# A change to a kernel

A Trainium2 kernel in Tile for eight cores. Each change is traced through the code before it is run; then its result is given, and at the end why.

## The inputs

From the reference program:

~~~python
kernel_name = 'mk_adj_resnorm_d4_adj_r2_e2d566'
~~~

The reference program's inputs, by name, type and shape, before any split over the cores:

~~~text
x: bfloat16 [4096, 128]
adj: bfloat16 [4096, 4096]
L0_gnn_W_in: bfloat16 [128, 128]
L0_gnn_W_out: bfloat16 [128, 128]
L1_gnn_t: bfloat16 [1]
L1_gnn_alpha: bfloat16 [1]
L1_gnn_W: bfloat16 [128, 128]
L1_gnn_b: bfloat16 [128]
L2_gnn_W0: bfloat16 [3, 128, 128]
L2_gnn_b0: bfloat16 [128]
L2_gnn_W1: bfloat16 [3, 128, 128]
L2_gnn_b1: bfloat16 [128]
L3_gnn_beta1: bfloat16 [1]
L3_gnn_beta2: bfloat16 [1]
~~~

## The kernel

This version passes the check below.

~~~python
import heapq
from concourse import mybir
import concourse.bass as bass
from concourse.masks import make_identity
F32 = mybir.dt.float32
BF = mybir.dt.bfloat16
OP = mybir.AluOpType
ACT = mybir.ActivationFunctionType
AX = mybir.AxisListType
NC = 8
N = 4096
R = N // NC
H = 128
NT = R // 128
EPS = 1e-5
SHIFT = 20.0
BETA_MAX = 18.0
PIECE = 0.53
LAND = 1.8
CHUNK = 1.59
FIRST = 1.75
RS_AT = 2.2
def input_shard_spec():
    return {"adj": (("core_a", "core_b", "hbm"), None)}
def kernel(tc, ins, outs):
    nc = tc.nc
    with tc.sbuf_pool(name="persist", bufs=1) as sb, tc.sbuf_pool(name="work", bufs=4) as wk, \
            tc.psum_pool(name="psum", bufs=1) as ps:
        _body(tc, nc, ins, outs, sb, wk, ps)
class Line:
    def __init__(self):
        self.now, self.n, self.heap, self.free = 0.0, 0, [], {}
    def push(self, gen, at, rank=1, want=None, n=None, base=0.0):
        if n is None:
            self.n += 1
            n = self.n
        heapq.heappush(self.heap, (at, rank + base, n, gen, want, base))
    def add(self, gen, after=0.0, base=0.0):
        self.push(gen, self.now + after, base=base)
    def run(self):
        while self.heap:
            self.now, rank, n, gen, want, base = heapq.heappop(self.heap)
            if want:
                free = self.free.get(want[0], 0.0)
                if free > self.now + 1e-6:
                    self.push(gen, free, rank - base, want, n, base)
                    continue
                self.free[want[0]] = self.now + want[1]
            try:
                step = next(gen)
            except StopIteration:
                continue
            if isinstance(step, tuple):
                self.push(gen, self.now, step[2], step[:2], base=base)
            else:
                self.push(gen, self.now + step, base=base)
def on(engine, hop):
    def run(us, issue, wait=True, rank=0):
        yield (engine, us, rank)
        issue()
        if wait:
            yield us + hop
    return run
V, S, T, G = on("V", 0.14), on("S", 0.16), on("T", 0.17), on("G", 0.22)
def _body(tc, nc, ins, outs, sb, wk, ps):
    ps2 = tc.psum_pool(name="psum_small", bufs=1)
    psq = ps2.__enter__()
    adj, x = ins["adj"], ins["x"]
    ve, ac, pe, gp = nc.vector, nc.scalar, nc.tensor, nc.gpsimd
    def acc(name, dt=F32, w=512):
        return ps.tile([128, w], dt, name=name, tag="acc", bufs=4)
    def pq_(name, dt=F32, w=512):
        return psq.tile([128, w], dt, name=name, tag="pq", bufs=3)
    def tp_(name, dt=BF, w=512):
        return psq.tile([128, w], dt, name=name, tag="tp", bufs=1)
    A2 = [sb.tile([128, 2, NT, R], BF, name=f"A{q}") for q in range(NT)]
    A = [A2[c // 2][:, c % 2] for c in range(NC)]
    AT = sb.tile([128, NT, NC, R], BF, name="AT")
    X0 = sb.tile([128, NC, NT, H], BF, name="X0")
    xo = sb.tile([128, NT, H], BF, name="xo")
    ident = sb.tile([128, 128], BF, name="ident")
    make_identity(nc, ident[:])
    Win = sb.tile([128, H], BF, name="Win")
    for c in range(NC):
        rows = adj[:, c * R:(c + 1) * R].rearrange("(p t) j -> p t j", t=NT)
        if c == 0:
            for u in range(NT):
                nc.sync.dma_start(out=A[0][:, u, :], in_=rows[:, u, :])
            pid = nc.scalar.partition_id()
            nc.scalar.dma_start(out=xo[:], in_=x[bass.ds(pid * R, R), :].rearrange("(p t) f -> p t f", t=NT))
            nc.scalar.dma_start(out=Win[:], in_=ins["L0_gnn_W_in"][:, :])
        else:
            nc.sync.dma_start(out=A[c], in_=rows)
    sc = sb.tile([128, 3], BF, name="sc")
    for i, nm in enumerate(["L1_gnn_alpha", "L3_gnn_beta1", "L3_gnn_beta2"]):
        nc.sync.dma_start(out=sc[:, i:i + 1], in_=ins[nm][:].unsqueeze(0).to_broadcast([128, 1]))
    def wload(name, ap):
        w = sb.tile([128, H], BF, name=name)
        nc.sync.dma_start(out=w[:], in_=ap)
        return w
    Wout = wload("Wout", ins["L0_gnn_W_out"][:, :])
    W1n = wload("W1n", ins["L1_gnn_W"][:, :])
    b1bc = wload("b1bc", ins["L1_gnn_b"][:].unsqueeze(0).to_broadcast([128, H]))
    Wc = [[wload(f"Wc{l}{k}", ins[f"L2_gnn_W{l}"][k, :, :]) for k in range(3)] for l in range(2)]
    cb = []
    for l in range(2):
        t = sb.tile([128, H], BF, name=f"cb{l}")
        gp.memset(t[:], 0.0)
        nc.sync.dma_start(out=t[0:1, :], in_=ins[f"L2_gnn_b{l}"][:].unsqueeze(0))
        cb.append(t)
    ones = sb.tile([128, 128], BF, name="ones")
    gp.memset(ones[:], 1.0)
    mhalf = sb.tile([128, 2], F32, name="mhalf")
    gp.memset(mhalf[:], -0.5)
    def gbuf(name):
        return [sb.tile([128, NC, 258], BF, name=f"{name}{q}") for q in range(NT)]
    ga, gb_, gc = (gbuf(n) for n in ("ga", "gb", "gc"))
    G1, G2, GT, GH, GT2 = ([g[:, :, 0:H] for g in l] for l in (ga, gb_, gc, ga, gb_))
    GA = [[g[:] for g in l] for l in (gc, ga)]
    FO = [g[:, :, 0:2 * H].rearrange("p c (t f) -> p c t f", t=2) for g in gb_[:2]]
    PA = sb.tile([128, NC, R], BF, name="PA")
    RA = sb.tile([128, NC, R], BF, name="RA")
    PS = sb.tile([128, NC, 8], BF, name="PS")
    RS = sb.tile([128, NC, 8], BF, name="RS")
    XT = sb.tile([128, NT, 128], BF, name="XT")
    XW = sb.tile([128, NT, H], BF, name="XW")
    XN = [sb.tile([128, NT, 258], BF, name=f"XN{l}") for l in range(2)]
    XB = [sb.tile([128, NT, 128], BF, name=f"XB{l}") for l in range(2)]
    epsrow = sb.tile([128, 2], F32, name="epsrow")
    gp.memset(epsrow[:, 0:1], 0.0)
    gp.memset(epsrow[:, 1:2], EPS)
    for l in range(2):
        gp.memset(XN[l][:, :, 256:258], 1.0)
    nsem = 3 + 4 * 10
    with tc.collective(replica_groups=[list(range(NC))],
                       shared_outs=[g[:] for g in ga + gb_ + gc + [RA, RS, X0]], sems=nsem) as cc:
        semi = iter(cc.sems)
        link = [cc, semi]
        line = Line()
        arrive = {}
        def send(dst, src, key=None):
            if key is not None:
                arrive[key] = line.now + LAND
            cc, semi = link
            s = next(semi)
            inc = cc.remote_dma_broadcast_einops(dst, src, remote_sem=s, repeat="R p f -> S p R f")
            cc.wait_inc(s, inc, acquire=[dst])
        scf = sb.tile([128, 3], F32, name="scf")
        alpha = scf[:, 0:1]
        om_alpha = sb.tile([128, 1], F32, name="om_alpha")
        bh = sb.tile([128, 1], F32, name="bh")
        spare = sb.tile([128, 1], F32, name="spare")
        rs = sb.tile([128, NT, 6], F32, name="rs")
        asum = sb.tile([128, NT, R], F32, name="asum")
        E = mybir.EngineType
        order = tc.manual_schedule(engines={E.PE, E.DVE, E.Activation, E.Pool})
        order.__enter__()
        if True:
            warm = acc("warm")
            ac.activation(spare[:], mhalf[:, 0:1], ACT.Sqrt, scale=-1.0)
            for _ in range(8):
                pe.matmul(warm[:, 0:128], lhsT=ident[:], rhs=ident[:], start=True, stop=True)
            def swap(dst, src):
                t = next(semi)
                n = cc.remote_dma_broadcast_einops(dst[:], src[:], remote_sem=t, rearrange="R p S f -> S p R f")
                cc.wait_inc(t, n, acquire=[dst[:]])
            def x_turned():
                p = pq_("xt", BF)
                for u in range(NT):
                    pe.transpose(p[:, u * 128:(u + 1) * 128], xo[:, u, :], ident[:])
                ac.activation(XT[:], p[:].rearrange("p (t f) -> p t f", t=NT), ACT.Copy)
            def x_times_w():
                p = acc("xw")
                for u in range(NT):
                    pe.matmul(p[:, u * 128:(u + 1) * 128], lhsT=XT[:, u, :], rhs=Win[:], start=True, stop=True)
                ac.activation(XW[:], p[:].rearrange("p (t f) -> p t f", t=NT), ACT.Copy)
            def gather_xw():
                dst = X0[:].rearrange("p c t f -> p c (t f)")
                k = next(semi)
                n = cc.remote_dma_broadcast_einops(dst, XW[:].rearrange("p t f -> p (t f)"), remote_sem=k,
                                                   repeat="R p f -> S p R f")
                cc.wait_inc(k, n, acquire=[X0[:]])
            def column_side(c):
                pp = acc(f"pp{c}")
                for it in range(NT):
                    pe.matmul(pp[:], lhsT=xo[:, it, :], rhs=A[c][:, it, :], start=it == 0, stop=it == NT - 1)
                ac.activation(PA[:, c, 0:R], pp[:], ACT.Copy)
                if c == 4:
                    gather_xw()
                if 4 <= c <= 5:
                    gp.tensor_tensor(asum[:], A[3] if c == 4 else asum[:], A[c], op=OP.add)
                if c == NC - 1:
                    swap(RA, PA)
            pend = [(d, t) for d in (0, 1, 2, 6, 7, None) for t in range(NT)]
            dve = [1.0]
            def arrival(d):
                return 15.4 if d is None else FIRST * (d > 0) + CHUNK * d
            def row_sums(until):
                while pend and dve[0] + 0.3 <= until and max(arrival(pend[0][0]), dve[0]) + 0.3 <= until:
                    d, t = pend.pop(0)
                    dve[0] = max(arrival(d), dve[0]) + 0.34
                    junk = wk.tile([128, R], BF, name="junk", bufs=2)
                    k = 3 if d is None else d if d < 3 else d - 2
                    if d is None and t >= 2:
                        ac.activation(junk[:], asum[:, t, :], ACT.Copy, accum_out=rs[:, t, k:k + 1])
                        continue
                    ve.tensor_scalar(junk[:], (asum if d is None else A[d])[:, t, :], 1.0, None, op0=OP.mult,
                                     op1=OP.add, accum_out=rs[:, t, k:k + 1])
            def transposes(c, at):
                pts = [(tp_ if (2 * c + u) % 4 == 3 else pq_)(f"pt{c}_{u}", BF, 2 * R) for u in range(2)]
                steps = [(t, it) for it in range(NT) for t in range(NT)] if c == 0 else \
                    [(t, it) for t in range(NT) for it in range(NT)]
                for t, it in steps:
                    o = (t % 2) * R + it * 128
                    pe.transpose(pts[t // 2][:, o:o + 128], A[c][:, it, t:R:NT], ident[:])
                for t in range(NT):
                    src = pts[t // 2][:, (t % 2) * R:(t % 2 + 1) * R]
                    csl = PS[:, c, 2 * t:2 * t + 2].bitcast(F32)
                    if t % 2:
                        ac.activation(AT[:, t, c, :], src, ACT.Copy, accum_out=csl)
                    else:
                        row_sums(at + 0.27 * t + 0.4)
                        dve[0] = max(dve[0], at + 0.27 * t + 0.4) + 0.34
                        ve.tensor_scalar(AT[:, t, c, :], src, 1.0, None, op0=OP.mult, op1=OP.add, accum_out=csl)
                if c == NC - 1:
                    swap(RS, PS)
            clock, cols, turned = 2.0, 1, 1
            transposes(0, 0.5)
            column_side(0)
            x_turned()
            clock += 1.35
            while turned < NC:
                if cols < NC and clock >= CHUNK * cols + FIRST:
                    column_side(cols)
                    cols += 1
                elif turned < cols:
                    transposes(turned, clock)
                    turned += 1
                    if turned == 2:
                        x_times_w()
                else:
                    clock += 0.1
                    continue
                clock += 0.86 if clock < 4.8 else 1.05
                if turned == NC - 1:
                    ve.tensor_copy(out=scf[:], in_=sc[:])
                    ve.tensor_scalar(om_alpha[:], scf[:, 0:1], -1.0, 1.0, op0=OP.mult, op1=OP.add)
                    ve.tensor_scalar(bh[:], scf[:, 1:2], float(H) ** -0.5, None, op0=OP.mult)
            row_sums(999.0)
            line.free = {"V": dve[0] - clock + 0.4, "S": 1.5}
            yps = {}
            def l0_mm(it, c):
                if it not in yps:
                    yps[it] = acc(f"yp{it}")
                for q in range(NT):
                    pe.matmul(yps[it][:, 0:128], lhsT=AT[:, q, c, it * 128:(it + 1) * 128], rhs=X0[:, c, q, :],
                              start=(q, c) == (0, 0), stop=(q, c) == (NT - 1, NC - 1))
        dd, rr = (sb.tile([128, 2 * NT], F32, name=n) for n in ("dd", "rr"))
        inv1, od = (sb.tile([128, NT], F32, name=n) for n in ("inv1", "od"))
        deg, rrow, rcol = dd[:, 0:NT], rr[:, 0:NT], rr[:, NT:]
        def ln_stats(v, mv, rank=0):
            st = wk.tile([128, 6], F32, name="st")
            yield from V(0.2, lambda: ve.bn_stats(st[:], v), True, rank)
            yield from V(0.08, lambda: ve.bn_aggr(mv, st[:]), True, rank)
        def layernorm(v, dst, rank=0):
            mv = wk.tile([128, 2], F32, name="mv")
            yield from ln_stats(v, mv[:], rank)
            va = wk.tile([128, 1], F32, name="va")
            rstd = wk.tile([128, 1], F32, name="rstd")
            if rank:
                yield from V(0.07, lambda: ve.tensor_scalar(va[:], mv[:, 1:2], EPS, None, op0=OP.add), True, rank)
                yield from G(0.51, lambda: gp.tensor_tensor(rstd[:], va[:], mhalf[:, 0:1], op=OP.pow))
                yield from G(0.77, lambda: gp.tensor_scalar(dst, v, mv[:, 0:1], rstd[:], op0=OP.subtract, op1=OP.mult))
            else:
                yield from S(0.1, lambda: ac.activation(va[:], mv[:, 1:2], ACT.Sqrt, bias=EPS))
                yield from V(0.07, lambda: ve.reciprocal(rstd[:], va[:]))
                yield from V(0.26, lambda: ve.tensor_scalar(dst, v, mv[:, 0:1], rstd[:], op0=OP.subtract, op1=OP.mult))
        def load_table(fn):
            yield from S(1.5, lambda: ac.activation(spare[:], mhalf[:, 0:1], fn, scale=-1.0), False)
        def transposed(dst, src, scale=None):
            p = tp_("tp", BF, 128)[:, 0:128]
            yield from T(0.07, lambda: pe.transpose(p, src, ident[:]))
            kw = {} if scale is None else {"scale": scale}
            yield from S(0.2, lambda: ac.activation(dst, p, ACT.Copy, **kw))
        X1 = sb.tile([128, NT, H], BF, name="X1")
        X1T = sb.tile([128, NT, 128], BF, name="X1T")
        W1T = sb.tile([128, H], BF, name="W1T")
        big = sb.tile([1, 2], F32, name="big")
        flag = sb.tile([1, 1], mybir.dt.int32, name="flag")
        half = [asum[:, 2 * u:2 * u + 2, :] for u in range(2)]
        yo = XT[:].rearrange("p t f -> p (t f)")
        w0 = sb.tile([128, NT, H], F32, name="w0")
        ready = set()
        def small():
            yield 14.0
            z = wk.tile([128, NT], F32, name="zo")
            u = wk.tile([128, NT], F32, name="uo")
            for op in (lambda: ve.tensor_scalar(od[:], deg, alpha, om_alpha[:], op0=OP.mult, op1=OP.add),
                       lambda: ve.tensor_scalar(z[:], od[:], 0.0, None, op0=OP.is_equal),
                       lambda: ve.tensor_tensor(u[:], od[:], z[:], op=OP.add),
                       lambda: ve.reciprocal(inv1[:], u[:]),
                       lambda: ve.tensor_scalar(z[:], z[:], -1.0, 1.0, op0=OP.mult, op1=OP.add),
                       lambda: ve.tensor_tensor(inv1[:], inv1[:], z[:], op=OP.mult)):
                yield from V(0.08, op)
            yield 10.0
            for op in (lambda: ve.tensor_scalar(big[:], scf[0:1, 1:3], -1.0, None, op0=OP.mult),
                       lambda: ve.tensor_tensor(big[:], big[:], scf[0:1, 1:3], op=OP.max),
                       lambda: ve.tensor_tensor(big[:, 0:1], big[:, 0:1], big[:, 1:2], op=OP.max),
                       lambda: ve.tensor_scalar(flag[:], big[:, 0:1], BETA_MAX, None, op0=OP.is_gt)):
                yield from V(0.08, op)
        def out_side():
            yield RS_AT
            v3 = [RA[:, 2 * k:2 * k + 2, :] for k in range(4)]
            yield from G(2.1, lambda: gp.tensor_tensor(half[1], v3[2], v3[3], op=OP.add), False)
            yield from V(1.1, lambda: ve.tensor_tensor(half[0], v3[0], v3[1], op=OP.add), False)
            yield from V(0.1, lambda: ve.tensor_reduce(deg, rs[:], axis=AX.X, op=OP.add), False)
            yield from V(0.1, lambda: ve.tensor_reduce(dd[:, NT:], RS[:].bitcast(F32).rearrange("p r t -> p t r"),
                                                       axis=AX.X, op=OP.add))
            z, u = (wk.tile([128, 2 * NT], F32, name=n) for n in ("zd", "ud"))
            yield from V(0.07, lambda: ve.tensor_scalar(z[:], dd[:], 0.0, None, op0=OP.is_le))
            yield from V(0.08, lambda: ve.scalar_tensor_tensor(u[:], dd[:], 0.0, z[:], op0=OP.max, op1=OP.add))
            yield from V(0.12, lambda: ve.reciprocal(rr[:], u[:]))
            yield from V(1.1, lambda: ve.tensor_tensor(half[0], half[0], half[1], op=OP.add))
            yield from V(0.55, lambda: ve.tensor_tensor(yo, half[0][:, 0, :], half[0][:, 1, :], op=OP.add))
            for it in range(NT):
                p2 = pq_("p2")[:, 0:128]
                yield from T(0.07, lambda: pe.matmul(p2, lhsT=yo[:, it:R:NT], rhs=Wout[:], start=True, stop=True), False)
                line.add(out_add(it, p2), 0.24)
        def out_add(it, p2):
            yield from V(0.26, lambda: ve.scalar_tensor_tensor(w0[:, it, :], p2, rcol[:, it:it + 1], xo[:, it, :],
                                                               op0=OP.mult, op1=OP.add))
            ready.add(it)
        def l0_main():
            line.add(small())
            line.add(out_side())
            for it in range(NT):
                for c in range(NC):
                    yield from T(PIECE / 2, lambda: l0_mm(it, c), False, 1)
                if it == 1:
                    line.add(transposed(W1T[:], W1n[:]))
                line.add(l0_tail(it, yps[it]), PIECE / 2 + 0.17, 0.1 * it)
            yield from main()
        def l0_tail(it, yp):
            while it not in ready:
                yield 0.05
            v2 = wk.tile([128, H], F32, name="v2")
            yield from V(0.26, lambda: ve.scalar_tensor_tensor(v2[:], yp[:, 0:128], rrow[:, it:it + 1], w0[:, it, :],
                                                               op0=OP.mult, op1=OP.add))
            yield from layernorm(v2[:], X1[:, it, :])
            send(G1[it], X1[:, it, :], ("G1", it))
            yield from transposed(X1T[:, it, :], X1[:, it, :], om_alpha[:])
        def prod(G, key, tag, feat_major, emit, pre=None):
            p = [acc(f"{tag}{it}") for it in range(NT)]
            todo = {it: list(range(NT)) for it in range(NT)}
            while todo:
                pick = [(it, q) for it in todo for q in todo[it] if line.now >= arrive.get((key, q), 1e9)]
                if not pick:
                    yield 0.05
                    continue
                it, q = pick[0]
                first, last = len(todo[it]) == NT, len(todo[it]) == 1
                todo[it].remove(q)
                def some(cs):
                    for c in cs:
                        a = AT[:, q, c, it * 128:(it + 1) * 128]
                        g = G[q][:, c, :]
                        pe.matmul(p[it][:, 0:128], lhsT=g if feat_major else a, rhs=a if feat_major else g,
                                  start=first and c == 0, stop=last and c == NC - 1)
                for c in range(0, NC, 4):
                    yield from T(PIECE / 2, lambda: some(range(c, c + 4)), False, 1)
                if last:
                    del todo[it]
                    line.add(emit(it, p[it], p[it][:, 128:256]), PIECE / 2 + 0.17)
                    if pre:
                        yield from T(0.14, lambda: pre(it, p[it][:, 128:256]), False, 0)
                else:
                    yield PIECE / 2 - 0.1
        X2 = sb.tile([128, NT, H], BF, name="X2")
        X2T = sb.tile([128, NT, 128], BF, name="X2T")
        def pre1(it, pq):
            pe.matmul(pq, lhsT=X1T[:, it, :], rhs=W1T[:], start=True, stop=False)
        def emit1(it, p, pq):
            y = wk.tile([128, 128], BF, name="y1")
            yield from S(0.25, lambda: ac.activation(y[:], p[:, 0:128], ACT.Copy, scale=alpha))
            yield from T(0.07, lambda: pe.matmul(pq, lhsT=y[:], rhs=W1T[:], start=False, stop=True))
            v = wk.tile([128, H], F32, name="v0")
            yield from V(0.26, lambda: ve.scalar_tensor_tensor(v[:], pq, inv1[:, it:it + 1], b1bc[:],
                                                               op0=OP.mult, op1=OP.add))
            v2 = wk.tile([128, H], F32, name="v2")
            yield from V(0.2, lambda: ve.scalar_tensor_tensor(v2[:], v[:], 0.0, X1[:, it, :], op0=OP.max, op1=OP.add))
            yield from layernorm(v2[:], X2[:, it, :])
            send(G2[it], X2[:, it, :], ("G2", it))
            yield from transposed(X2T[:, it, :], X2[:, it, :])
        Hh = sb.tile([128, NT, H], BF, name="Hh")
        HhT = sb.tile([128, NT, 128], BF, name="HhT")
        turned, exped = [], set()
        def cheb(l, Gin, kin, Gt, kt, xT, tail):
            T1 = sb.tile([128, NT, H], BF, name=f"T1_{l}")
            T1T = sb.tile([128, NT, 128], BF, name=f"T1T_{l}")
            def emit_a(it, p, _):
                yield from V(0.26, lambda: ve.tensor_copy(out=T1[:, it, :], in_=p[:, 0:128]))
                send(Gt[it], T1[:, it, :], (kt, it))
                yield from transposed(T1T[:, it, :], T1[:, it, :])
                turned.append(it)
            def pre_b(it, pq):
                pe.matmul(pq, lhsT=ones[:], rhs=cb[l][:], start=True, stop=False)
                pe.matmul(pq, lhsT=xT[:, it, :], rhs=Wc[l][0][:], start=False, stop=False)
                pe.matmul(pq, lhsT=T1T[:, it, :], rhs=Wc[l][1][:], start=False, stop=False)
            def emit_b(it, p, pq):
                t2 = wk.tile([128, 128], BF, name="t2")
                yield from V(0.26, lambda: ve.scalar_tensor_tensor(t2[:], p[:, 0:128], 2.0, xT[:, it, :],
                                                                   op0=OP.mult, op1=OP.subtract))
                yield from T(0.07, lambda: pe.matmul(pq, lhsT=t2[:], rhs=Wc[l][2][:], start=False, stop=True))
                line.add(elu_exp(it, pq, e := wk.tile([128, H], F32, name="ee")), 0.0, 0.1 * it)
                yield from tail(it, pq, e, p)
            def elu_exp(it, pq, e):
                m = wk.tile([128, H], F32, name="em")
                yield from S(0.25, lambda: ac.activation(m[:], pq, ACT.Relu, scale=-1.0), False)
                yield 0.4
                yield from S(0.2, lambda: ac.activation(e[:], m[:], ACT.Exp, scale=-1.0))
                exped.add((l, it))
            yield from prod(Gin, kin, f"ca{l}_", False, emit_a)
            yield from prod(Gt, kt, f"cb{l}_", True, emit_b, pre_b)
        def tail_h(it, pq, e, p):
            r = wk.tile([128, H], F32, name="er")
            yield from V(0.26, lambda: ve.tensor_scalar(r[:], pq, 0.0, -1.0, op0=OP.max, op1=OP.add))
            while (0, it) not in exped:
                yield 0.05
            yield from V(0.25, lambda: ve.tensor_tensor(Hh[:, it, :], e[:], r[:], op=OP.add))
            send(GH[it], Hh[:, it, :], ("GH", it))
            yield from transposed(HhT[:, it, :], Hh[:, it, :])
        mine = {}
        def attn_send(l, it, xn, bank):
            p = bank[:, 256:320].bitcast(BF)
            yield from T(0.07, lambda: pe.transpose(p, xn, ident[:]))
            if l == 0:
                yield from S(0.2, lambda: ac.activation(XN[l][:, it, 0:128], p, ACT.Copy, scale=float(H) ** -0.5), False)
            else:
                yield from V(0.2, lambda: ve.tensor_copy(out=XN[l][:, it, 0:128], in_=p))
            if l == 0:
                yield from S(0.2, lambda: ac.activation(XB[l][:, it, :], p, ACT.Copy, scale=bh[:]), False)
            else:
                yield from V(0.17, lambda: ve.tensor_scalar(XB[l][:, it, :], XN[l][:, it, 0:128], scf[:, 2:3], None,
                                                            op0=OP.mult), False)
            send(GA[l][it][:, :, 0:128], XN[l][:, it, 0:128], (f"GA{l}", it))
            mine[l, it] = line.now + 0.3
        def tail_x3(it, pq, e, p):
            r = wk.tile([128, H], F32, name="er")
            yield from V(0.26, lambda: ve.scalar_tensor_tensor(r[:], pq, 0.0, X2[:, it, :], op0=OP.max, op1=OP.add), False)
            while (1, it) not in exped:
                yield 0.05
            v = wk.tile([128, H], F32, name="v2")
            yield from V(0.2, lambda: ve.tensor_tensor(v[:], r[:], e[:], op=OP.add))
            mv = wk.tile([128, 2], F32, name="mv")
            yield from ln_stats(v[:], mv[:])
            ab = wk.tile([128, 2], F32, name="ab")
            yield from V(0.07, lambda: ve.scalar_tensor_tensor(ab[:], mv[:, 1:2].to_broadcast([128, 2]),
                                                               1e-24 * EPS / H, epsrow[:], op0=OP.max, op1=OP.add))
            rs2 = wk.tile([128, 2], F32, name="rs2")
            yield from G(0.51, lambda: gp.tensor_tensor(rs2[:, 0:1], ab[:, 0:1], mhalf[:, 0:1], op=OP.pow))
            line.add(x3_norm(it, v, mv, ab, rs2))
            xn = wk.tile([128, H], BF, name="xn")
            yield from V(0.26, lambda: ve.tensor_scalar(xn[:], v[:], mv[:, 0:1], rs2[:, 0:1], op0=OP.subtract,
                                                        op1=OP.mult))
            yield from attn_send(0, it, xn[:], p)
        def x3_norm(it, v, mv, ab, rs2):
            yield from G(0.51, lambda: gp.tensor_tensor(rs2[:, 1:2], ab[:, 1:2], mhalf[:, 0:1], op=OP.pow))
            yield from V(0.26, lambda: ve.tensor_scalar(XN[0][:, it, 128:256], v[:], mv[:, 0:1], rs2[:, 1:2],
                                                        op0=OP.subtract, op1=OP.mult))
            send(GA[0][it][:, :, 128:258], XN[0][:, it, 128:258], ("GV0", it))
        def masks():
            for g in range(NC):
                q, c = g // 2, 4 * (g % 2)
                for u in range(0, 4, 2):
                    yield from V(0.35, lambda: ve.tensor_scalar(
                        A[g][:, u:u + 2, :], AT[:, q, c + u:c + u + 2, :], 0.0, 1e-30, op0=OP.is_gt, op1=OP.max),
                        False, 2)
                    yield 1.1
        def main():
            yield from prod(G1, "G1", "a1_", True, emit1, pre1)
            line.add(load_table(ACT.Exp), 3.8)
            line.add(masks(), 2.0)
            yield from cheb(0, G2, "G2", GT, "T1", X2T, tail_h)
            yield from cheb(1, GH, "GH", GT2, "T2", HhT, tail_x3)
            yield from attn((tail_a, tail_b))
        X4 = sb.tile([128, NT, H], BF, name="X4")
        scores = {}
        def score_bank():
            if not scores:
                ps2.__exit__(None, None, None)
                scores["ctx"] = tc.psum_pool(name="psum_scores", bufs=1, reuse_waits="tile")
                scores["pool"] = scores["ctx"].__enter__()
            return scores["pool"]
        def attn(tails):
            po, Ps, done = {}, {}, {}
            todo = [(l, it, q) for l in range(2) for it in range(NT) for q in range(NT)]
            total, groups = len(todo), []
            count = {}
            def score(s_, cs, l, it, q):
                for c in cs:
                    pe.matmul(s_[:, c, :], lhsT=GA[l][q][:, c, 0:128], rhs=XB[l][:, it, :], start=True, stop=True)
                return s_
            def soft(n, s_):
                l, it, q = groups[n]
                e = wk.tile([128, NC, 128], BF, name="e", bufs=3)
                P = wk.tile([128, NC, 128], BF, name="P", bufs=4)
                parts = 2 if n >= total - 2 else 1
                for u in range(parts):
                    k = slice(NC // parts * u, NC // parts * (u + 1))
                    yield from S(0.905 if parts == 1 else 0.48, lambda: ac.activation(
                        e[:, k, :], s_[:, k, :], ACT.Exp, bias=-SHIFT), False, 1)
                    if u == parts - 1:
                        done[n] = line.now + 0.95 / parts
                    yield 1.05 if parts == 1 else 0.63
                    b = slice(u, u + 1) if parts == 2 else slice(0, 2)
                    four = [t[:].rearrange("p (b k) i -> p b k i", b=2)[:, b] for t in (P, e)]
                    yield from V(0.61 / parts, lambda: ve.tensor_tensor(
                        four[0], four[1], A2[q][:, b, :, 128 * it:128 * (it + 1)], op=OP.min), u == parts - 1)
                Ps[n] = P
                if n == total - 1:
                    line.add(load_table(ACT.Sqrt))
            def pv(n, cs):
                l, it, q = groups[n]
                k = count[l, it] = count.get((l, it), 0) + (0 in cs)
                if k == 1 and 0 in cs:
                    po[l, it] = acc(f"po{l}_{it}")
                for c in cs:
                    pe.matmul(po[l, it][:, 0:129], lhsT=Ps[n][:, c, :], rhs=GA[l][q][:, c, 128:257],
                              start=k == 1 and c == 0, stop=k == NT and c == NC - 1)
            def may_score(l, it, q):
                if len(turned) < 2 * NT:
                    return False
                n = len(groups) - 2
                need = [mine.get((l, it), 1e9), arrive.get((f"GA{l}", q), 1e9), done.get(n, 1e9) if n >= 0 else 0.0]
                return line.now >= max(need)
            nv = 0
            while nv < total:
                n = len(groups)
                ready = [g for g in todo if may_score(*g)] if n - nv < 4 else []
                if ready:
                    todo.remove(ready[0])
                    groups.append(ready[0])
                    s_ = score_bank().tile([128, NC, 128], F32, name="s", tag="s", bufs=2)
                    for c in range(0, NC, 4):
                        yield from T(PIECE / 2, lambda: score(s_, range(c, c + 4), *ready[0]), False, 1)
                    line.add(soft(n, s_), PIECE / 2 + 0.17)
                elif nv in Ps:
                    for c in range(0, NC, 4):
                        yield from T(PIECE / 2, lambda: pv(nv, range(c, c + 4)), False, 1)
                    l, it, q = groups[nv]
                    nv += 1
                    if count[l, it] == NT:
                        line.add(tails[l](it, po[l, it]), PIECE / 2 + 0.17)
                else:
                    yield 0.05
        def tail_a(it, p):
            rz = wk.tile([128, 1], F32, name="rz")
            yield from V(0.07, lambda: ve.reciprocal(rz[:], p[:, 128:129]))
            z = wk.tile([128, H], F32, name="ya")
            yield from V(0.2, lambda: ve.tensor_scalar(z[:], p[:, 0:128], rz[:], None, op0=OP.mult))
            y = XN[1][:, it, 128:256]
            yield from V(0.2, lambda: ve.scalar_tensor_tensor(y, z[:], 0.3, z[:], op0=OP.mult, op1=OP.max))
            sq = wk.tile([128, H], F32, name="sq")
            ss = wk.tile([128, 2], F32, name="ss")
            yield from V(0.26, lambda: ve.scalar_tensor_tensor(sq[:], y, 1.0, y, op0=OP.mult, op1=OP.mult,
                                                               accum_out=ss[:, 0:1]), False)
            send(GA[1][it][:, :, 128:258], XN[1][:, it, 128:258], ("GV1", it))
            yield 0.4
            yield from V(0.07, lambda: ve.tensor_scalar(ss[:, 1:2], ss[:, 0:1], 1e-24, None, op0=OP.max))
            rn = wk.tile([128, 1], F32, name="rn")
            yield from G(0.51, lambda: gp.tensor_tensor(rn[:], ss[:, 1:2], mhalf[:, 0:1], op=OP.pow))
            xn = wk.tile([128, H], BF, name="xn")
            yield from V(0.17, lambda: ve.tensor_scalar(xn[:], y, rn[:], None, op0=OP.mult))
            yield from attn_send(1, it, xn[:], p)
        def tail_b(it, p):
            rz = wk.tile([128, 1], F32, name="rz")
            yield from V(0.07, lambda: ve.reciprocal(rz[:], p[:, 128:129]), False)
            y = wk.tile([128, H], F32, name="ya")
            z = wk.tile([128, H], F32, name="yz")
            v2 = wk.tile([128, H], F32, name="v2")
            rank = 0 if it == NT - 1 else 2
            yield from S(0.25, lambda: ac.activation(z[:], p[:, 0:128], ACT.Relu, scale=0.7))
            yield from V(0.26, lambda: ve.scalar_tensor_tensor(y[:], p[:, 0:128], 0.3, z[:], op0=OP.mult, op1=OP.add),
                         True, rank)
            yield from V(0.2, lambda: ve.scalar_tensor_tensor(v2[:], y[:], rz[:], XN[0][:, it, 128:256],
                                                              op0=OP.mult, op1=OP.add), True, rank)
            yield from layernorm(v2[:], X4[:, it, :], rank)
            h, u = divmod(it, 2)
            send(FO[h][:, :, u, :], X4[:, it, :])
            us = slice(0, 2) if h == 0 else slice(u, u + 1)
            if h == 1 or u == 1:
                nc.sync.dma_start(
                    out=outs[0].rearrange("(c p t) f -> p c t f", c=NC, t=NT)[:, :, 2 * h + us.start:2 * h + us.stop, :],
                    in_=FO[h][:, :, us, :])
        line.add(l0_main())
        line.run()
        order.__exit__(None, None, None)
        pss, ps3 = scores["pool"], scores["ctx"]
    def row_max_attn(l, tail):
        S = AT[:, 0:2].rearrange("p q c i -> p (q c i)").bitcast(F32)
        P = X0[:].rearrange("p c t f -> p (c t f)")
        for it in range(NT):
            for g in range(NC):
                q, c = g // 2, 4 * (g % 2)
                s_ = acc("rs")
                pe.matmul(s_[:], lhsT=XN[l][:, it, 0:128], rhs=GA[l][q][:, c:c + 4, 0:128], start=True, stop=True)
                mt = pss.tile([128, 4, 128], BF, name="mt", tag="s", bufs=2)
                for k in range(4):
                    pe.transpose(mt[:, k, :], A[g][:, k, it * 128:(it + 1) * 128], ident[:])
                sg = S[:, g * R:(g + 1) * R]
                m = wk.tile([128, R], F32, name="P", bufs=4)
                ve.tensor_scalar(m[:], mt[:].rearrange("p k i -> p (k i)"), 0.5, None, op0=OP.is_gt)
                ve.scalar_tensor_tensor(sg, s_[:], scf[:, 1 + l:2 + l], m[:], op0=OP.mult, op1=OP.mult)
                ve.tensor_scalar(m[:], m[:], 1e9, -1e9, op0=OP.mult, op1=OP.add)
                ve.tensor_tensor(sg, sg, m[:], op=OP.add)
            nmx = wk.tile([128, 1], F32, name="ss")
            ve.tensor_reduce(nmx[:], S, axis=AX.X, op=OP.max)
            ve.tensor_scalar(nmx[:], nmx[:], -1.0, None, op0=OP.mult)
            ac.activation(P, S, ACT.Exp, bias=nmx[:])
            po = acc("rpo")
            for g in range(NC):
                q, c = g // 2, 4 * (g % 2)
                pt = pss.tile([128, R], BF, name="rpt", tag="s", bufs=2)
                for k in range(4):
                    j = g * R + k * 128
                    pe.transpose(pt[:, k * 128:(k + 1) * 128], P[:, j:j + 128], ident[:])
                ve.tensor_copy(out=PA[:, g, 0:R], in_=pt[:])
                for k in range(4):
                    pe.matmul(po[:, 0:129], lhsT=PA[:, g, k * 128:(k + 1) * 128], rhs=GA[l][q][:, c + k, 128:257],
                              start=g == 0 and k == 0, stop=g == 7 and k == 3)
            for _ in tail(it, po):
                pass
    redo = nc.values_load(flag[0:1, 0:1], min_val=0, max_val=1)
    with tc.If(redo > 0):
        with tc.collective(replica_groups=[list(range(NC))], shared_outs=[g[:] for g in ga + gb_[:2]], sems=12) as cc2:
            link[:] = [cc2, iter(cc2.sems)]
            row_max_attn(0, tail_a)
            row_max_attn(1, tail_b)
    ps3.__exit__(None, None, None)
~~~

## The check

Each version is built for the chip and then run in the instruction-level simulator with its race detector on. The run must end, and the outputs must be finite and agree with the reference within bounds. A version can fail by a data race, a semaphore race, a deadlock, NaN or inf, wrong values, a read of memory that it has not written, or a refusal by the build. The simulator fills memory that was never written with NaN and refuses most reads of bytes that still belong to an earlier tile. Tile gives a tile its slot at its first write; tiles of one tag take their slots in the order in which the code first writes them, while other ready work may be reordered; a deadlock over slots is found when the kernel is built. The race detector takes semaphore waits and drains, with what follows from them, as order. Queue order serves between TensorE's matmuls and transposes, except in the row-tile case below; on another engine it does not order a compute instruction's write after an earlier compute instruction's read, whatever the distance. It also counts as data races, when nothing orders them, two engines on one PSUM bank and 32-partition quadrant, reads included; two matmuls from different row tiles of one tiling mode into one bank and quadrant; and two Pool instructions in which different Q7 cores both read or both write the same 16 partitions, the cores being counted from each operand's start partition. A wait on an engine's compute instruction covers its earlier compute instructions. Most reads of SBUF or PSUM bytes last written under another tensor's name are refused, padding included.

## Change 1, to the kernel above

~~~diff
--- before.py
+++ after.py
@@ -287,7 +287,6 @@
         W1T = sb.tile([128, H], BF, name="W1T")
         big = sb.tile([1, 2], F32, name="big")
         flag = sb.tile([1, 1], mybir.dt.int32, name="flag")
-        half = [asum[:, 2 * u:2 * u + 2, :] for u in range(2)]
         yo = XT[:].rearrange("p t f -> p (t f)")
         w0 = sb.tile([128, NT, H], F32, name="w0")
         ready = set()
@@ -310,18 +309,16 @@
                 yield from V(0.08, op)
         def out_side():
             yield RS_AT
-            v3 = [RA[:, 2 * k:2 * k + 2, :] for k in range(4)]
-            yield from G(2.1, lambda: gp.tensor_tensor(half[1], v3[2], v3[3], op=OP.add), False)
-            yield from V(1.1, lambda: ve.tensor_tensor(half[0], v3[0], v3[1], op=OP.add), False)
+            z, u = (wk.tile([128, 2 * NT], F32, name=n) for n in ("zd", "ud"))
+            yield from V(1.15, lambda: ve.tensor_tensor(RA[:, 0:4], RA[:, 0:4], RA[:, 4:8], op=OP.add), False)
             yield from V(0.1, lambda: ve.tensor_reduce(deg, rs[:], axis=AX.X, op=OP.add), False)
             yield from V(0.1, lambda: ve.tensor_reduce(dd[:, NT:], RS[:].bitcast(F32).rearrange("p r t -> p t r"),
-                                                       axis=AX.X, op=OP.add))
-            z, u = (wk.tile([128, 2 * NT], F32, name=n) for n in ("zd", "ud"))
+                                                       axis=AX.X, op=OP.add), False)
+            yield from V(0.62, lambda: ve.tensor_tensor(RA[:, 0:2], RA[:, 0:2], RA[:, 2:4], op=OP.add), False)
             yield from V(0.07, lambda: ve.tensor_scalar(z[:], dd[:], 0.0, None, op0=OP.is_le))
+            yield from V(0.35, lambda: ve.tensor_tensor(yo, RA[:, 0], RA[:, 1], op=OP.add), False)
             yield from V(0.08, lambda: ve.scalar_tensor_tensor(u[:], dd[:], 0.0, z[:], op0=OP.max, op1=OP.add))
-            yield from V(0.12, lambda: ve.reciprocal(rr[:], u[:]))
-            yield from V(1.1, lambda: ve.tensor_tensor(half[0], half[0], half[1], op=OP.add))
-            yield from V(0.55, lambda: ve.tensor_tensor(yo, half[0][:, 0, :], half[0][:, 1, :], op=OP.add))
+            yield from V(0.12, lambda: ve.reciprocal(rr[:], u[:]), False)
             for it in range(NT):
                 p2 = pq_("p2")[:, 0:128]
                 yield from T(0.07, lambda: pe.matmul(p2, lhsT=yo[:, it:R:NT], rhs=Wout[:], start=True, stop=True), False)
~~~

### Trace

1. The diff, hunk by hunk.
 - Hunk 1 removes `half`, two fp32 views of `asum` ([128, 2, 512] each). `yo` stays as the [128, 512] bf16 view of `XT`.
 - Hunk 2, allocation: `z, u` move to the top of `out_side`. Tags `zd` and `ud`, pool `wk`, bufs 4.
 - Hunk 2, adds: the Pool add into `half[1]` and the DVE add into `half[0]` go. New DVE adds run in place in `RA`: 0:4 += 4:8, then 0:2 += 2:4, then `yo` = `RA[:, 0]` + `RA[:, 1]`.
 - Hunk 2, pacing: the `RS` reduce, the `yo` add and the reciprocal now pass `False`, so the generator goes on without the hop.
 - No semaphore, PSUM tag or send is added or removed.

2. Removal of `half`. Is it named elsewhere? In the printed code only `out_side` used it, and all four uses are gone. `asum` keeps its writers (`gp.tensor_tensor(asum[:], ...)` at c = 4 and 5) and its readers in `row_sums`. Nothing overwrites it later now, so a write-after-read against those readers disappears. The Pool queue loses the only instruction that `out_side` gave it, and no explicit wait went with it.

3. Shapes and dtypes. `RA` is [128, 8, 512] bf16. First trip: `RA[:, 0:4]` and `RA[:, 4:8]` are both [128, 4, 512], output [128, 4, 512]. Middle: `RA[:, 0:2]` and `RA[:, 2:4]` are [128, 2, 512]. Last: `RA[:, 0]` and `RA[:, 1]` are [128, 512], and `yo` is 4·128 = 512 wide. All operands are in SBUF, bf16, starting at partition 0, so the two-input quadrant hazard of the Vector engine is absent. An elementwise bf16 add output already appears as `ve.tensor_tensor(Hh[:, it, :], ...)`, so a builder check on accumulation has no accumulator or reduction here to catch.

4. Can the overlap of input and output corrupt an element? In add 1 the output is exactly in0; in1 is disjoint. Add 2 is alike. The Trainium skill's VectorE page warns of partial overlap when a 2-port mode splits one source in halves, but says `tensor_tensor` has no 2-port mode. Here the overlap is exact and element k is read before it is written at the same address. No element is read after another element's write. This closes on the addresses.

5. Which blocks are summed? After add 1: s0 = 0+4, s1 = 1+5, s2 = 2+6, s3 = 3+7. After add 2: s0+s2 = 0+4+2+6 and s1+s3 = 1+5+3+7. The last add takes both. All eight contributions are in once, as the old tree had them.

6. Who writes `RA` before the first read? `swap(RA, PA)` sends on every core, and `cc.wait_inc(t, n, acquire=[dst[:]])` attaches the whole of `RA` to the completion. Add 1 reads all of 0:8, so it needs that acquire before it can run; its write to 0:4 is in the same instruction. Could a peer's write land after the local write? The awaited count n covers the broadcast into this `RA`, and the printed code issues `swap(RA, PA)` only once, at c = 7. No other send names `RA`: G1, G2, GT, GH, GT2, GA and FO all lie in `ga`, `gb_` and `gc`. A late remote write is excluded.

7. Is `RA` read as a source of peers' data later? `row_max_attn` uses `PA`, `X0`, `XN`, `GA` and `A`; `cc2` lists `ga + gb_[:2]`. The destroyed contents have no later reader.

8. Ordering among the DVE adds. Queue order alone does not serve, since the DRAIN does not make a same-engine read-after-write safe. Add 2 reads what add 1 wrote, a RAW that Tile tracks and turns into a semaphore wait; that completion also covers add 1's reads of 0:4, so add 2's write of 0:2 is ordered. The `yo` add reads 0 and 1, written by add 2, so it waits likewise. Its write to `XT` follows the PE reads in `x_times_w` and the ACT write in `x_turned`; the old code's last add wrote the same view, and Tile's access history records those readers, so a wait stands there too.

9. Does a `False` let a consumer be issued before its producer? In `on`, `issue()` runs before the optional `yield us + hop`, and the body is one generator, so trace order is its text order: add 1, deg reduce, `RS` reduce, add 2, z, `yo`, u, `rr`, then the four matmuls. z reads `dd`, both halves written before; u reads z; `rr` reads u; the matmul reads `yo` after its add. `out_add` is queued by `line.add` after each matmul, hence after `rr`. `l0_tail` spins on `ready`, filled only after `out_add`, so `rrow` is written first too. `small` sleeps 14.0 before reading `deg`, which is issued just after add 1. Flags change only the schedule.

10. Slots. `z` and `u` are made once each, so tags `zd` and `ud` take one slot of four whatever the place of the call. `p2` has four tiles in tag `pq` with three slots: p2[0] to p2[2] fill them, and p2[3] waits for `out_add(0)`. The four matmuls have rank 0 against rank 1 for `l0_mm`, so they go out about 0.07 apart, and p2[3] stands in PE order before `out_add(0)` is traced at +0.24. Could that cycle? `out_add(0)` needs p2[0], `rcol` and `xo`. DVE entries ahead of it are the adds, `dd`, z, u and `rr`; any `l0_tail` is held by `ready`. None needs a PE instruction behind p2[3]. No cycle.

11. The earlier p2 position among the `l0_mm` pieces. A `yps` accumulation may now be interrupted by p2 matmuls, each with `start=True`. That clears only its own bank; `pq` and `acc` are different pools and live tiles never share a bank, so the open group keeps its bits. PE may stall on `yo`, which waits on `RA` arrival; the peers sent their part before this phase, so no core waits on another's later progress.

12. The tp slot. W1T at `it == 1` and the X1T transposes share one slot. Each ACT copy is issued about 0.24 after its transpose, and ACT entries ahead of it (the layernorm Sqrt) depend on DVE results of earlier PE work. Earlier readiness of `w0` shifts these, but no ACT entry needs a PE entry behind the waiting transpose. `v2`, `mv`, `va` and `rstd` have four slots for four tails.

13. Precision. Two intermediate levels are now rounded to bf16, relative up to 2^-8 each, where they were fp32. The inputs in `PA` were already bf16 and the result `yo` was bf16 before. The sum is divided by the column degree, added to `xo` and layer-normalised into bf16. The added error is of the size already present, so wrong values seem unlikely.

14. Weighing. No certain fault was found. The riskiest new access is the local in-place write to the shared buffer `RA`; `cc.wait_inc(t, n, acquire=[dst[:]])` with the single `swap(RA, PA)` closes it. What remains is the tighter rounding and a reordering effect in the manual schedule, both small. The forecast is a pass.

Verdict before the run: it passes the check (chance of passing: 87 in 100).

### Result

The version read memory that it had not written, or went out of bounds.

~~~text
concourse.bass_interp.WorkerFailure: Worker process crashed during simulation: 1 (exit code 1), 4 (exit code 1), 5 (exit code 1), 6 (exit code 1), 7 (exit code 1), 8 (exit code 1)
Worker 1 raised RuntimeError: Attempt to read data for sbuf tensor inv1_511 (id: 84) accessed memory that's uninitialized
(The other workers' errors are in this exception's `raised`, and on stderr.)
~~~

## Trying a fix

The message, of which only worker 1's line is printed, says that `inv1_511` was read unwritten. Its last write is in `small()`, which yields 14.0 and then traces six DVE operations about 0.22 apart, so the final multiply is traced near 15.1. `emit1` reads `inv1[:, it:it + 1]`, but only arrivals of `G1` time it. The shorter DVE chain of `out_side`, with its three added `False` arguments, fills `ready` earlier and relieves the queue of the `l0_tail` steps. By estimate block 3 then lands near 12.9 and the first `emit1` read is traced near 14.4, ahead of the writer, so Tile has no write to order it after. A repair must trace the writer first. A flag in `ready` does so whatever the pacing; a smaller delay only moves the margin.

~~~diff
--- before.py
+++ after.py
@@ -302,4 +302,5 @@
                        lambda: ve.tensor_tensor(inv1[:], inv1[:], z[:], op=OP.mult)):
                 yield from V(0.08, op)
+            ready.add("inv1")
             yield 10.0
             for op in (lambda: ve.tensor_scalar(big[:], scf[0:1, 1:3], -1.0, None, op0=OP.mult),
@@ -381,4 +382,6 @@
             yield from S(0.25, lambda: ac.activation(y[:], p[:, 0:128], ACT.Copy, scale=alpha))
             yield from T(0.07, lambda: pe.matmul(pq, lhsT=y[:], rhs=W1T[:], start=False, stop=True))
+            while "inv1" not in ready:
+                yield 0.05
             v = wk.tile([128, H], F32, name="v0")
             yield from V(0.26, lambda: ve.scalar_tensor_tensor(v[:], pq, inv1[:, it:it + 1], b1bc[:],
~~~

Every `emit1` read is now traced after the last write of `inv1`, so Tile records the dependency. `small` needs only DVE turns and values traced long before, hence the poll ends. The string cannot meet the integer keys of `ready`. A held `emit1` keeps its bank a little longer, but its send follows it and gates the next product, so no slot cycle appears. The remaining risk is another order kept only by delays, or the bf16 rounding. Chance of passing: 88 in 100.

The patched version passed the check.

The run confirms that `ready.add("inv1")` and the loop in `emit1` cure the fault; the patched version was not run on a chip. The bf16 adds all stay; an early `emit1` may wait for `small()`. The diff adds `False` to four steps, not "three": the middle add counts too. "unwritten" concerns the first write, `ve.reciprocal`, 14.66 at the earliest. `small()`'s read of `deg` still rests on `yield 14.0`.

## Why change 1 failed

The deciding rule is in the code: `line.run()` fixes issue order and `manual_schedule` covers DVE. A read issued ahead of every write has no producer to wait for. Before the change only the later progress of layer 1, against the writer's `yield 14.0`, kept the order; `out_side` now reaches its first `p2` matmul about 1.31 sooner (2.75 after `RS_AT` instead of 4.06, V free). A chip would be harmed (not run): that read takes whatever bytes lie there.

The trace in hindsight. Step 9 asked whether a consumer may be issued before its producer, but followed the names in `out_side`, plus `deg`: "`small` sleeps 14.0 before reading `deg`". It stopped at what `small()` reads and did not ask what it writes, nor who reads that. "Flags change only the schedule" was taken as harmless, although in this kernel the schedule is the issue order.

The code shows the gap: `out_add` fills `ready` for `l0_tail`, `arrive` gates `prod`, `exped` gates the tails, but nothing gated `emit1` on `small()` until the patched version. A rough sum without contention gives tail 3 at about 8.65, its send near 10.48, arrival 12.28 and the first `emit1` read near 13.63, already below 14.66. So the old order likely hung on V contention that the change relieves.

Step 12 saw that "Earlier readiness of `w0` shifts these" but checked only slots. Step 14 ranked the reordering as small without a number. Steps 4 to 8 hold: the in-place adds in `RA` were not the fault.

To carry over. When an edit changes the estimated times in a line that fixes issue order, list every generator that starts on a fixed delay. For each value it writes, compare the last write that a reader needs with the new issue time of the earliest reader that no flag gates; for each value it reads, compare that read with the writer's new issue time.
